# A change to a kernel

A Trainium2 kernel in raw Bass. Each change is traced through the code before it is run; then its result is given, and at the end why.

## The inputs

The reference program's inputs, by name, type and shape:

~~~text
x: float32 [8, 512, 32, 32]
L0_conv_Wq: float32 [512, 512]
L0_conv_bq: float32 [512]
L0_conv_Wk: float32 [512, 512]
L0_conv_bk: float32 [512]
L0_conv_Wv: float32 [512, 512]
L0_conv_bv: float32 [512]
L1_conv_weight: float32 [512, 512, 3, 3]
L1_conv_bias: float32 [512]
L1_conv_mask_weight: float32 [512]
L1_conv_filter: float32 [512, 1]
~~~

## The kernel

This version passes the check below. Parts that the changes do not touch are left out, as marked.

~~~python
from contextlib import ExitStack
import concourse.bass as bass
from concourse import mybir
F32 = mybir.dt.float32
F16 = mybir.dt.float16
I32 = mybir.dt.int32
ALU = mybir.AluOpType
ACT = mybir.ActivationFunctionType
AX = mybir.AxisListType
P = 128
B, C, HW = 8, 512, 32
S = HW * HW
NC = C // P
HALF = 512
TOK = 128
D = 64
SEG = C // D
HPI = S // TOK
HPH = HALF // TOK
GRP = 16
WSCALE = 256.0
EPS = 1e-5
ROUND = 12582912.0
MAGIC = float(0x5F3759DF)
UNITS = SEG
MAX_QUOTA = [3, 3, 3, 3, 3, 1, 0, 0]
C_ID, C_GRP, C_ONE, C_IOTA, C_POS, C_END = 0, 128, 256, 320, 352, 384
B_Q, B_K, B_CONV, B_MASKW, B_FILT = 0, 4, 8, 12, 16
class Count:
    def __init__(self, per):
        self.n, self.per, self.i, self.entry = 0, per, None, 0
    def loop(self, i):
        self.i, self.entry = i, self.n
    def done(self, passes):
        assert self.n - self.entry == self.per, (self.n - self.entry, self.per)
        self.i, self.n = None, self.entry + self.per * passes
    def value(self):
        return self.n if self.i is None else self.i * self.per + self.n
# ... lines 39 to 50 left out
def build(nc, x, wqT, wkT, wvT, chan, bv, wc, const, out):
    x_img = x.rearrange("b (c p) s -> b p c s", p=P)
    out_img = out.rearrange("b (c p) s -> b p c s", p=P)
    x1 = nc.dram_tensor("x1_scratch", (B, C, S), F32, kind="Internal").ap()
    x1_img = x1.rearrange("b (c p) s -> b p c s", p=P)
    top = ExitStack()
    with top:
        def sem(name):
            return top.enter_context(nc.semaphore(name))
        def sb(stack, name, shape, dt):
            return stack.enter_context(nc.sbuf_tensor(name, shape, dt))
        cst = sb(top, "cst", [P, C_END], F32)
        prm = sb(top, "prm", [P, 20], F32)
# ... lines 64 to 69 left out
        rstd = sb(top, "rstd", [P, NC], F32)
        nbias = sb(top, "nbias", [P, NC], F32)
# ... lines 72 to 74 left out
        bank = [top.enter_context(nc.psum_tensor(f"bank{k}", [P, 512], F32)) for k in range(8)]
# ... lines 76 to 78 left out
        qk_bank = bank[7]
        s_const = sem("const_loaded")
        s_stat = sem("stat_step")
        s_passed = sem("passed")
        s1 = {n: sem(n) for n in (
            "w_loaded0", "w_loaded1", "w_hi_done", "w_split", "x_loaded", "xr_loaded0", "xr_loaded1", "kb_clear", "xn_ready", "xn_hi", "xn_split",
            "qk_ready", "qk_out", "qk_hi", "qk_split", "qk_moved", "ring_full", "ring_free",
            "min_done", "shift_sent", "shift_row", "scores_full", "exp_done", "pv_done", "sum0", "sum1",
            "recip_done", "o_done", "resid_done", "x1_stored", "value_out")}
        def statistics(dve, xin, step):
            def chain(ins):
                ins.then_inc(s_stat, 1)
                step.n += 1
            def sync():
                dve.wait_ge(s_stat, step.value())
            def moments(c):
                for k in range(2):
                    chain(dve.bn_stats(bn[:, c, k], xin[:, c, k * 512:(k + 1) * 512]))
            def aggregate():
                sync()
                dve.sem_inc(s_passed, 1)
                for c in range(NC):
                    chain(dve.bn_aggr(mv[:, c], bn[:, c]))
# ... lines 102 to 129 left out
        STAT_STEPS = 2 * NC + NC + 3 + 3 + 12 + 1
        STAT_AGG = 3 * NC
        STAT_DEV = STAT_AGG + 3
        def statistics_sum(pe, dst, k):
            if k == 0:
                return pe.matmul(dst[:, 0:2 * NC], grp, mv[:].rearrange("p c k -> p (c k)"),
                                 start=True, stop=True)
            return pe.matmul(dst[:, 0:NC], grp, dm[:], start=True, stop=True)
# ... lines 138 to 163 left out
        PER_RING = HPI * (16 + 1 + 1) + 2 * HPH + 2
        def tokens(s):
            return s // HPH, slice((s % HPH) * TOK, (s % HPH + 1) * TOK)
        st1.close()
        st2 = top.enter_context(ExitStack())
        cw_hi = sb(st2, "cw_hi", [P, 9, NC, C], F16)
        cw_lo = sb(st2, "cw_lo", [P, 9, NC, C], F16)
        cstage = sb(st2, "cstage", [P, 2, NC, C], F32)
        PW = HW + 2
        xc = sb(st2, "xc", [P, 2, NC, S], F32)
        xn2 = sb(st2, "xn2", [P, NC, S], F32)
        msk = sb(st2, "msk", [P, S], F32)
        pad_hi = sb(st2, "pad_hi", [P, 2, NC, PW, PW], F16)
        pad_lo = sb(st2, "pad_lo", [P, 2, NC, PW, PW], F16)
        rows = sb(st2, "rows", [P, NC, HW], F32)
        cols = sb(st2, "cols", [P, NC, HW], F32)
        wrow = sb(st2, "wrow", [P, NC, HW], F32)
        wcol = sb(st2, "wcol", [P, NC, HW], F32)
        mxy = sb(st2, "mxy", [P, 4, NC], F32)
        mwf = sb(st2, "mwf", [P, NC], F32)
        y_sb = sb(st2, "y_sb", [P, 2, 512], F32)
        s2 = {n: sem(n) for n in (
            "cw_loaded0", "cw_loaded1", "cw_hi_done", "cw_split", "pad_clear", "xc_loaded0", "xc_loaded1", "mask_step", "pad_ready", "sum2_full", "sum2_free",
            "conv_full", "conv_free", "y_out", "y_done", "y_stored0", "y_stored1")}
        MASK_STEPS = 3 * NC + 3 + 3 + 1 + 2 + 3 + 6 + 1 + 5 * NC
        block = top.enter_context(nc.Block())
        @block.sync
        def _(sp):
            sp.dma_start(cst[:], const).then_inc(s_const, 16)
            sp.dma_start(prm[:], chan).then_inc(s_const, 16)
            sp.dma_start(bv_row[:], bv.partition_broadcast(P)).then_inc(s_const, 16)
            sp.dma_start(xs[:], x_img[0]).then_inc(s1["x_loaded"], 16)
# ... lines 196 to 199 left out
            sp.dma_start(xr[:, 0], x_img[0][:, :, 0:HALF]).then_inc(s1["xr_loaded0"], 16)
            def move_qk(which, t, half, first=False):
                sp.wait_ge(s1["qk_split"], 2 + 8 * t + 4 * (which + 1))
                if not first:
# ... lines 204 to 217 left out
            def store_x1(t, img, half):
                sp.wait_ge(s1["resid_done"], 1 + 4 * (t + 1))
                sp.sem_inc(s_passed, 1)
                sp.dma_start(x1_img[img][:, :, half * HALF:(half + 1) * HALF], xr[:, half]).then_inc(s1["x1_stored"], 16)
# ... lines 222 to 245 left out
            sp.sem_inc(s1["x1_stored"], 16)
# ... lines 247 to 257 left out
            store_x1(2 * B - 1, B - 1, 1)
            sp.wait_ge(s1["x1_stored"], 16 + 16 * 2 * B)
            for k in range(9):
                if k >= 2:
                    sp.wait_ge(s2["cw_split"], k - 1)
                sp.dma_start(cstage[:, k % 2], wc[k].rearrange("(c p) n -> p c n", p=P)).then_inc(s2[f"cw_loaded{k % 2}"], 16)
            with sp.Fori(0, B // 2) as j:
                for b in range(2):
                    img = j * 2 + b
                    sp.wait_ge(s2["y_done"], 1 + img * 8)
                    sp.dma_start(xc[:, b], x1_img[img]).then_inc(s2[f"xc_loaded{b}"], 16)
        @block.tensor
        def _(pe):
            ring = Count(PER_RING)
            def take():
                pe.wait_ge(s1["ring_free"], ring.value() + 1)
                dst = v_ring[ring.n % 2]
                ring.n += 1
                return dst
            def stat_item(img, k):
                dst = take()
                pe.wait_ge(s_stat, img * STAT_STEPS + (STAT_AGG, STAT_DEV)[k])
                statistics_sum(pe, dst, k).then_inc(s1["ring_full"], 1)
            def project_qk(t, half, which, j):
                w = 1 - which
# ... lines 283 to 309 left out
            def den_item(h, par):
                dst = take()
                pe.wait_ge(s1["sum0"], 7 + 7 * (h + 1))
                pe.matmul(dst[0:D, :], ones, psum_acc[:, par, 0], start=True, stop=True)
                pe.wait_ge(s1["sum1"], 7 + 7 * (h + 1))
                pe.matmul(dst[D:P, :], ones, psum_acc[:, par, 1], start=True, stop=True).then_inc(s1["ring_full"], 1)
# ... lines 316 to 398 left out
            pe.sem_inc(s2["conv_full"], 9)
            with pe.Fori(0, B // 2) as j:
                for b in range(2):
                    img = j * 2 + b
                    for k in range(2):
                        pe.wait_ge(s2["sum2_free"], img * 2 + k + 1)
                        pe.wait_ge(s_stat, STAT_STEPS * B + img * STAT_STEPS + (STAT_AGG, STAT_DEV)[k])
                        statistics_sum(pe, qk_bank, k).then_inc(s2["sum2_full"], 1)
                    pe.wait_ge(s2["cw_split"], 9)
                    pe.wait_ge(s2["pad_ready"], img + 1)
                    for k in range(8):
                        co, hf = k // 2, k % 2
                        pe.wait_ge(s2["conv_free"], img * 8 + k + 1)
                        steps = [(tap, c, a, v) for tap in range(9) for c in range(NC) for a, v in
                                 ((cw_hi, pad_hi), (cw_hi, pad_lo), (cw_lo, pad_hi))]
                        for n, (tap, c, a, v) in enumerate(steps):
                            ky, kx = tap // 3, tap % 3
                            r0 = hf * (HW // 2) + ky
                            mm = pe.matmul(bank[k % 4][:].rearrange("p (r q) -> p r q", q=HW),
                                           a[:, tap, c, co * P:(co + 1) * P],
                                           v[:, b, c, r0:r0 + HW // 2, kx:kx + HW],
                                           start=(n == 0), stop=(n == len(steps) - 1))
                        mm.then_inc(s2["conv_full"], 1)
        @block.scalar
        def _(act):
            def normed(img, half, c):
                k = 4 * half + c
                act.wait_ge(s_stat, (img + 1) * STAT_STEPS)
                act.wait_ge(s1["xn_split"], img * 8 + k + 1)
                act.activation(xn32[:, c % 2], xs[:, c, half * HALF:(half + 1) * HALF], ACT.Identity,
                               bias=nbias[:, c:c + 1], scale=rstd[:, c:c + 1]).then_inc(s1["xn_ready"], 1)
            def qk_evacuate(t, which, j):
                act.wait_ge(s1["qk_ready"], 8 * t + 4 * which + j + 1)
                act.wait_ge(s1["qk_split"], 8 * t + 4 * which + j + 1)
                col = (B_K, B_Q)[which] + j
                act.activation(qk32[:, j % 2], qk_bank[:], ACT.Identity, bias=prm[:, col:col + 1],
                               scale=1.0 / WSCALE).then_inc(s1["qk_out"], 1)
            def exp_tile(h, u, e):
                act.wait_ge(s1["scores_full"], 16 * h + 2 * u + e + 1)
                act.wait_ge(s1["pv_done"], 16 * h + 2 * u + e + 1)
                act.wait_ge(s1[f"sum{e}"], 7 * h + (u + 4 if u < 4 else 7 + max(u - 4, 1)))
                act.activation(prob[:, (2 * u + e) % 8], sc_bank[(2 * u + e) % 4][:], ACT.Exp,
                               scale=float(D) ** -0.5).then_inc(s1["exp_done"], 1)
            def slot(img, s, more=True):
                h = img * HPI + s
                t = img * 2 + s // HPH
                r = s % HPH
                for u in range(UNITS):
                    exp_tile(h, u, 0)
                    exp_tile(h, u, 1)
                    if r < 2 and u % 2 and (s < HPH or more):
                        qk_evacuate(t + 1, r, u // 2)
                    if s == 3 and more and 1 <= u < 5:
                        normed(img + 1, 0, u - 1)
                    if s == 4 and more and u < 4:
                        normed(img + 1, 1, u)
            act.sem_inc(s1["exp_done"], 4)
            act.sem_inc(s1["qk_out"], 1)
            act.wait_ge(s_const, 48)
            for half in range(2):
                for c in range(NC):
# ... lines 460 to 470 left out
            act.sem_inc(s2["conv_free"], 4)
            act.sem_inc(s2["y_stored0"], 16)
            act.sem_inc(s2["y_stored1"], 16)
            with act.Fori(0, B // 2) as j:
                for b in range(2):
                    img = j * 2 + b
                    for k in range(8):
                        act.wait_ge(s2["conv_full"], 9 + img * 8 + k + 1)
                        act.wait_ge(s2[f"y_stored{k % 2}"], 16 + img * 64 + 16 * (k // 2))
                        act.activation(y_sb[:, k % 2], bank[k % 4][:], ACT.Identity,
                                       bias=prm[:, B_CONV + k // 2:B_CONV + k // 2 + 1],
                                       scale=1.0 / WSCALE).then_inc(s2["y_out"], 1)
                        act.wait_ge(s2["y_out"], img * 8 + k + 1)
                        act.sem_inc(s2["conv_free"], 1)
                        act.wait_ge(s2["y_done"], 9 + img * 8 + k + 1)
                        act.dma_start(out_img[img][:, k // 2, (k % 2) * 512:(k % 2 + 1) * 512],
                                      y_sb[:, k % 2]).then_inc(s2[f"y_stored{k % 2}"], 16)
            for k in range(2):
                act.wait_ge(s2[f"y_stored{k}"], 16 + 16 * 4 * B)
        @block.gpsimd
        def _(pool):
            def add_tile(h, s, kc):
                pool.wait_ge(s1["exp_done"], 4 + 16 * h + 2 * kc + 2)
                acc = psum_acc[:, s % 2, 1]
                pool.wait_ge(s1["sum1"], 7 + 7 * h + kc - 1)
                in0 = prob[:, 1] if kc == 1 else acc
                nc.gpsimd.tensor_tensor(acc, in0, prob[:, (2 * kc + 1) % 8], ALU.add).then_inc(s1["sum1"], 1)
            def residual(h, s):
                half, tok = tokens(s)
                pool.wait_ge(s1["o_done"], 1 + h + 1)
                o_v = o_sb[:].rearrange("p (j t) -> p j t", t=TOK)
                nc.gpsimd.tensor_tensor(xr[:, half, :, tok], xr[:, half, :, tok], o_v, ALU.add)\
                    .then_inc(s1["resid_done"], 1)
            def slot(img, s, prev=True):
                h = img * HPI + s
                for u in range(UNITS):
                    if u == 0 and prev:
                        add_tile(h - 1, (s - 1) % HPI, SEG - 1)
                    if u >= 2:
                        add_tile(h, s, u - 1)
                    if u == 2 and prev:
                        if s % HPH == 1:
                            pool.wait_ge(s1[f"xr_loaded{s // HPH}"], 16 * (img + 1))
                        residual(h - 1, (s - 1) % HPI)
            nc.gpsimd.memset(k_b[D:P], 0.0).then_inc(s1["kb_clear"], 1)
            nc.gpsimd.memset(q_b[D:P], 0.0).then_inc(s1["kb_clear"], 1)
            pool.wait_ge(s1["kb_clear"], 2)
            nc.gpsimd.memset(k_b[D:D + 1], 8.0).then_inc(s1["kb_clear"], 4)
            pool.sem_inc(s1["sum1"], 7)
            pool.sem_inc(s1["resid_done"], 1)
            slot(0, 0, prev=False)
            with pool.Fori(0, B - 1) as i:
                for s in range(1, HPI):
                    slot(i, s)
                slot(i + 1, 0)
            for s in range(1, HPI):
                slot(B - 1, s)
            add_tile(B * HPI - 1, HPI - 1, SEG - 1)
            residual(B * HPI - 1, HPI - 1)
            pool.wait_ge(s1["x1_stored"], 16 + 16 * 2 * B)
            nc.gpsimd.memset(pad_lo[:], 0.0).then_inc(s2["pad_clear"], 1)
            pool.sem_inc(s2["y_done"], 9)
            with pool.Fori(0, B // 2) as j:
                for b in range(2):
                    img = j * 2 + b
                    pool.wait_ge(s2[f"xc_loaded{b}"], 16 * (j + 1))
                    for k in range(8):
                        co, hf = k // 2, k % 2
                        pool.wait_ge(s2["y_out"], img * 8 + k + 1)
                        nc.gpsimd.tensor_tensor(y_sb[:, k % 2], y_sb[:, k % 2],
                                                xc[:, b, co, hf * 512:(hf + 1) * 512], ALU.add)\
                            .then_inc(s2["y_done"], 1)
        @block.vector
        def _(dve):
            ring = Count(PER_RING)
            step = Count(STAT_STEPS)
            def item():
                dve.wait_ge(s1["ring_full"], ring.value() + 1)
                src = v_ring[ring.n % 2]
                ring.n += 1
                return src
# ... lines 552 to 568 left out
            def add_tile(h, s, kc):
                dve.wait_ge(s1["exp_done"], 4 + 16 * h + 2 * kc + 1)
                acc = psum_acc[:, s % 2, 0]
                dve.wait_ge(s1["sum0"], 7 + 7 * h + kc - 1)
                in0 = prob[:, 0] if kc == 1 else acc
                dve.tensor_tensor(acc, in0, prob[:, (2 * kc) % 8], ALU.add).then_inc(s1["sum0"], 1)
# ... lines 575 to 597 left out
            def den_item(h, s):
                src = item()
                dve.wait_ge(s1["resid_done"], h + 1)
                dve.reciprocal(o_sb[:], src[:]).then_inc(s1["ring_free"], 1)
                dve.wait_ge(s1["ring_free"], 2 + ring.value())
                dve.wait_ge(s1["pv_done"], 8 + 16 * (h + 1))
                dve.tensor_tensor(o_sb[:], pv_bank[:], o_sb[:], ALU.mult).then_inc(s1["o_done"], 1)
# ... lines 605 to 693 left out
            den_item(B * HPI - 1, HPI - 1)
            dve.wait_ge(s1["x1_stored"], 16 + 16 * 2 * B)
            dve.sem_inc(s2["sum2_free"], 1)
            dve.memset(pad_hi[:], 0.0).then_inc(s2["pad_clear"], 1)
            for k in range(9):
                dve.wait_ge(s2[f"cw_loaded{k % 2}"], 16 * (k // 2 + 1))
                hi, lo = (t_[:, k].rearrange("p c n -> p (c n)") for t_ in (cw_hi, cw_lo))
                src = cstage[:, k % 2].rearrange("p c n -> p (c n)")
                dve.tensor_scalar(hi, src, WSCALE, None, ALU.mult).then_inc(s2["cw_hi_done"], 1)
                dve.wait_ge(s2["cw_hi_done"], k + 1)
                dve.scalar_tensor_tensor(out=lo, in0=src, scalar=WSCALE, in1=hi,
                                         op0=ALU.mult, op1=ALU.subtract).then_inc(s2["cw_split"], 1)
            dve.wait_ge(s2["pad_clear"], 2)
            dve.tensor_scalar(mwf[:], prm[:, B_FILT:B_FILT + NC], 1.0, None, ALU.is_equal).then_inc(s2["mask_step"], 1)
            dve.wait_ge(s2["mask_step"], 1)
            dve.tensor_tensor(mwf[:], mwf[:], prm[:, B_MASKW:B_MASKW + NC], ALU.mult).then_inc(s2["mask_step"], 1)
            mstep = Count(2 * MASK_STEPS)
            mstep.n = 2
            step.per = 2 * STAT_STEPS
            def chain(ins):
                ins.then_inc(s2["mask_step"], 1)
                mstep.n += 1
            def sync():
                dve.wait_ge(s2["mask_step"], mstep.value())
            iota = cst[:, C_IOTA:C_IOTA + HW].unsqueeze(1).broadcast_to([P, NC, HW])
            place = cst[:, C_POS:C_POS + HW].unsqueeze(1).broadcast_to([P, NC, HW])
            def over_hw(v):
                return v.unsqueeze(2).broadcast_to([P, NC, HW])
            with dve.Fori(0, B // 2) as j:
                step.loop(j)
                mstep.loop(j)
                for b in range(2):
                    img = j * 2 + b
                    dve.wait_ge(s2[f"xc_loaded{b}"], 16 * (j + 1))
                    moments, aggregate, centre, finish = statistics(dve, xc[:, b], step)
                    for c in range(NC):
                        moments(c)
                    aggregate()
                    for k, part in enumerate((centre, finish)):
                        dve.wait_ge(s2["sum2_full"], img * 2 + k + 1)
                        part(qk_bank)
                        dve.wait_ge(s_stat, step.value())
                        dve.sem_inc(s2["sum2_free"], 1)
                    for c in range(NC):
                        chain(dve.tensor_scalar(xn2[:, c], xc[:, b, c], rstd[:, c:c + 1], nbias[:, c:c + 1],
                                                ALU.mult, ALU.add))
                    sync()
                    for c in range(NC):
                        v = xn2[:, c].rearrange("p (h w) -> p h w", w=HW)
                        chain(dve.tensor_reduce(rows[:, c], v, AX.X, ALU.add))
                        chain(dve.tensor_reduce(cols[:, c], v.rearrange("p h w -> p w h"), AX.X, ALU.add))
                    sync()
                    chain(dve.tensor_tensor(wrow[:], rows[:], iota, ALU.mult))
                    chain(dve.tensor_tensor(wcol[:], cols[:], iota, ALU.mult))
                    chain(dve.tensor_reduce(mxy[:, 2], rows[:], AX.X, ALU.add))
                    sync()
                    chain(dve.tensor_reduce(mxy[:, 0], wrow[:], AX.X, ALU.add))
                    chain(dve.tensor_reduce(mxy[:, 1], wcol[:], AX.X, ALU.add))
                    chain(dve.tensor_scalar(mxy[:, 2], mxy[:, 2], 1e-9, None, ALU.max))
                    sync()
                    chain(dve.reciprocal(mxy[:, 3], mxy[:, 2]))
                    sync()
                    for a in range(2):
                        chain(dve.tensor_tensor(mxy[:, a], mxy[:, a], mxy[:, 3], ALU.mult))
                    sync()
                    chain(dve.tensor_scalar(mxy[:, 0:2], mxy[:, 0:2], 1.0, float(HW), ALU.max, ALU.min))
                    sync()
                    chain(dve.tensor_scalar(mxy[:, 0:2], mxy[:, 0:2], ROUND, ROUND, ALU.add, ALU.subtract))
                    sync()
                    chain(dve.tensor_scalar(mxy[:, 0:2], mxy[:, 0:2], 2.0 / (HW - 1), -1.0 - 2.0 / (HW - 1),
                                            ALU.mult, ALU.add))
                    sync()
                    for a, w in enumerate((wrow, wcol)):
                        chain(dve.tensor_tensor(w[:], place, over_hw(mxy[:, a]), ALU.subtract))
                    sync()
                    for w in (wrow, wcol):
                        chain(dve.scalar_tensor_tensor(out=w[:], in0=w[:], scalar=-1.0, in1=w[:],
                                                       op0=ALU.mult, op1=ALU.max))
                    sync()
                    for w in (wrow, wcol):
                        chain(dve.tensor_tensor(w[:], w[:], over_hw(mwf[:]), ALU.mult))
                    sync()
                    chain(dve.tensor_scalar(wrow[:], wrow[:], -1.0, 1.0, ALU.mult, ALU.add))
                    dve.wait_ge(s2["conv_full"], 1 + img * 8)
                    for c in range(NC):
                        sync()
                        m3 = msk[:].rearrange("p (h w) -> p h w", w=HW)
                        chain(dve.tensor_tensor(m3, wrow[:, c].unsqueeze(2).broadcast_to([P, HW, HW]),
                                                wcol[:, c].unsqueeze(1).broadcast_to([P, HW, HW]), ALU.subtract))
                        sync()
                        chain(dve.scalar_tensor_tensor(out=msk[:], in0=msk[:], scalar=-1.0, in1=xn2[:, c],
                                                       op0=ALU.max, op1=ALU.mult))
                        sync()
                        chain(dve.tensor_scalar(msk[:], msk[:], 0.0, None, ALU.max))
                        sync()
                        inner = (slice(None), b, c, slice(1, HW + 1), slice(1, HW + 1))
                        chain(dve.tensor_copy(pad_hi[inner], m3))
                        sync()
                        chain(dve.tensor_tensor(pad_lo[inner], m3, pad_hi[inner], ALU.subtract))
                    sync()
                    dve.sem_inc(s2["pad_ready"], 1)
            step.done(B // 2)
            mstep.done(B // 2)
_INS = ["x", "wqT", "wkT", "wvT", "chan", "bv", "wc", "const"]
# ... lines 798 to 805 left out
def kernel(**inputs):
# ... lines 807 to 824 left out
    args = [nc.dram_tensor(k, arrays[k].shape, mybir.dt.from_np(arrays[k].dtype), kind="ExternalInput").ap()
            for k in _INS]
    out = nc.dram_tensor("out", (B, C, S), F32, kind="ExternalOutput").ap()
# ... lines 828 to 831 left out
~~~

## The check

Each version is built for the chip and then run in the instruction-level simulator with its race detector on. The run must end, and the outputs must be finite and agree with the reference within bounds. A version can fail by a data race, a semaphore race, a deadlock, NaN or inf, wrong values, a read of memory that it has not written, or a refusal by the build. The simulator fills memory that was never written with NaN and refuses most reads of bytes that still belong to an earlier tile.

## Change 1, to the kernel above

~~~diff
--- before.py
+++ after.py
@@ -166,26 +166,40 @@
             return s // HPH, slice((s % HPH) * TOK, (s % HPH + 1) * TOK)
         st1.close()
         st2 = top.enter_context(ExitStack())
-        cw_hi = sb(st2, "cw_hi", [P, 9, NC, C], F16)
-        cw_lo = sb(st2, "cw_lo", [P, 9, NC, C], F16)
-        cstage = sb(st2, "cstage", [P, 2, NC, C], F32)
         PW = HW + 2
-        xc = sb(st2, "xc", [P, 2, NC, S], F32)
-        xn2 = sb(st2, "xn2", [P, NC, S], F32)
-        msk = sb(st2, "msk", [P, S], F32)
-        pad_hi = sb(st2, "pad_hi", [P, 2, NC, PW, PW], F16)
-        pad_lo = sb(st2, "pad_lo", [P, 2, NC, PW, PW], F16)
+        PAIR = HW // 2
+        u_hi = sb(st2, "u_hi", [P, 4, 3, NC, C], F16)
+        u_lo = sb(st2, "u_lo", [P, 4, 3, NC, C], F16)
+        xo = sb(st2, "xo", [P, 2, NC, S], F32)
+        r_pad = sb(st2, "r_pad", [P, NC, PW, PW], F32)
+        v_hi = sb(st2, "v_hi", [P, 4, NC, PW, PAIR], F16)
+        v_lo = sb(st2, "v_lo", [P, 4, NC, PW, PAIR], F16)
+        v32 = sb(st2, "v32", [P, NC * PW * PAIR], F32)
+        g_mid = sb(st2, "g_mid", [P, NC, C], F32)
         rows = sb(st2, "rows", [P, NC, HW], F32)
         cols = sb(st2, "cols", [P, NC, HW], F32)
         wrow = sb(st2, "wrow", [P, NC, HW], F32)
         wcol = sb(st2, "wcol", [P, NC, HW], F32)
         mxy = sb(st2, "mxy", [P, 4, NC], F32)
         mwf = sb(st2, "mwf", [P, NC], F32)
-        y_sb = sb(st2, "y_sb", [P, 2, 512], F32)
+        g_row = [xo[:, 1, 0:2].rearrange("p a (b n) -> p (a b) n", n=C), g_mid[:],
+                 xo[:, 1, 2:4].rearrange("p a (b n) -> p (a b) n", n=C)]
+        v32_v = v32[:].rearrange("p (c h w) -> p c h w", c=NC, w=PAIR)
+        mask_v = v32[:, 0:2 * S].rearrange("p (a h w) -> p a h w", a=2, w=HW)
+        xo_pair = xo[:].rearrange("p b c (n two) -> p b c n two", two=2)
         s2 = {n: sem(n) for n in (
-            "cw_loaded0", "cw_loaded1", "cw_hi_done", "cw_split", "pad_clear", "xc_loaded0", "xc_loaded1", "mask_step", "pad_ready", "sum2_full", "sum2_free",
-            "conv_full", "conv_free", "y_out", "y_done", "y_stored0", "y_stored1")}
-        MASK_STEPS = 3 * NC + 3 + 3 + 1 + 2 + 3 + 6 + 1 + 5 * NC
+            "g_loaded0", "g_loaded1", "g_loaded2", "g_mixed", "u_cast", "u_split", "pad_clear", "x_in0", "x_in1",
+            "sum2_full", "sum2_free", "mask_step", "tables", "r_normed", "bias_in", "mask_out", "mask_used",
+            "relu_done", "v_made", "v_cast", "v_split", "conv_full", "conv_free", "y_stored0", "y_stored1")}
+        MASK_STEPS = 2 * NC + 3 + 3 + 1 + 2 + 3 + 6 + 1
+        U_ORDER = (0, 3, 2, 1)
+        GROUPS = 4 * NC
+        READS = (1, 2, 2, 1)
+        IMG_READS = NC * sum(READS)
+        def reads_to(pos, co):
+            if pos < 0:
+                return co + 1
+            return 4 + NC * sum(READS[:pos]) + READS[pos] * (co + 1)
         block = top.enter_context(nc.Block())
         @block.sync
         def _(sp):
@@ -257,15 +271,34 @@
                 slot(B - 1, s, nxt=s < HPI - 1, more=False)
             store_x1(2 * B - 1, B - 1, 1)
             sp.wait_ge(s1["x1_stored"], 16 + 16 * 2 * B)
-            for k in range(9):
-                if k >= 2:
-                    sp.wait_ge(s2["cw_split"], k - 1)
-                sp.dma_start(cstage[:, k % 2], wc[k].rearrange("(c p) n -> p c n", p=P)).then_inc(s2[f"cw_loaded{k % 2}"], 16)
-            with sp.Fori(0, B // 2) as j:
+            sp.dma_start(xo[:, 0], x1_img[0]).then_inc(s2["x_in0"], 16)
+            for ky in range(3):
+                for kx in (0, 2, 1):
+                    if ky > 0:
+                        if kx == 1:
+                            sp.wait_ge(s2["g_mixed"], 3 * ky)
+                        else:
+                            sp.wait_ge(s2["u_split"], 4 * ky)
+                            sp.wait_ge(s2["u_cast"], 4 * ky)
+                    sp.dma_start(g_row[kx], wc[3 * ky + kx].rearrange("(c p) n -> p c n", p=P))\
+                        .then_inc(s2[f"g_loaded{kx}"], 16)
+            sp.wait_ge(s2["u_split"], 12)
+            sp.wait_ge(s2["g_mixed"], 9)
+            sp.dma_start(xo[:, 1], x1_img[1]).then_inc(s2["x_in1"], 16)
+            def store_image(img, b, load):
+                for co in range(NC):
+                    sp.wait_ge(s2["conv_free"], IMG_READS * img + reads_to(3, co))
+                    sp.dma_start(out_img[img][:, co], xo[:, b, co]).then_inc(s2[f"y_stored{b}"], 16)
+                if load is not None:
+                    sp.wait_ge(s2[f"y_stored{b}"], 16 * NC * load)
+                    sp.dma_start(xo[:, b], x1_img[img + 2]).then_inc(s2[f"x_in{b}"], 16)
+            with sp.Fori(0, B // 2 - 1) as j:
                 for b in range(2):
-                    img = j * 2 + b
-                    sp.wait_ge(s2["y_done"], 1 + img * 8)
-                    sp.dma_start(xc[:, b], x1_img[img]).then_inc(s2[f"xc_loaded{b}"], 16)
+                    store_image(j * 2 + b, b, j + 1)
+            for b in range(2):
+                store_image(B - 2 + b, b, None)
+            for b in range(2):
+                sp.wait_ge(s2[f"y_stored{b}"], 16 * NC * (B // 2))
         @block.tensor
         def _(pe):
             ring = Count(PER_RING)
@@ -396,29 +429,32 @@
             weigh(B * HPI - 1, HPI - 1, SEG - 1)
             den_item(B * HPI - 1, 1)
             pe.wait_ge(s1["o_done"], B * HPI + 1)
-            pe.sem_inc(s2["conv_full"], 9)
-            with pe.Fori(0, B // 2) as j:
-                for b in range(2):
-                    img = j * 2 + b
-                    for k in range(2):
-                        pe.wait_ge(s2["sum2_free"], img * 2 + k + 1)
-                        pe.wait_ge(s_stat, STAT_STEPS * B + img * STAT_STEPS + (STAT_AGG, STAT_DEV)[k])
-                        statistics_sum(pe, qk_bank, k).then_inc(s2["sum2_full"], 1)
-                    pe.wait_ge(s2["cw_split"], 9)
-                    pe.wait_ge(s2["pad_ready"], img + 1)
-                    for k in range(8):
-                        co, hf = k // 2, k % 2
-                        pe.wait_ge(s2["conv_free"], img * 8 + k + 1)
-                        steps = [(tap, c, a, v) for tap in range(9) for c in range(NC) for a, v in
-                                 ((cw_hi, pad_hi), (cw_hi, pad_lo), (cw_lo, pad_hi))]
-                        for n, (tap, c, a, v) in enumerate(steps):
-                            ky, kx = tap // 3, tap % 3
-                            r0 = hf * (HW // 2) + ky
-                            mm = pe.matmul(bank[k % 4][:].rearrange("p (r q) -> p r q", q=HW),
-                                           a[:, tap, c, co * P:(co + 1) * P],
-                                           v[:, b, c, r0:r0 + HW // 2, kx:kx + HW],
+            pe.sem_inc(s2["conv_full"], GROUPS)
+            def stat2(img, k):
+                pe.wait_ge(s2["sum2_free"], img * 2 + k + 1)
+                pe.wait_ge(s_stat, STAT_STEPS * B + img * STAT_STEPS + (STAT_AGG, STAT_DEV)[k])
+                statistics_sum(pe, qk_bank, k).then_inc(s2["sum2_full"], 1)
+            def convolve(img, more=True):
+                for pos in range(4):
+                    pe.wait_ge(s2["u_split"], 9 if pos == 0 else 12)
+                    pe.wait_ge(s2["v_split"], img * 4 + pos + 2)
+                    for co in range(NC):
+                        pe.wait_ge(s2["conv_free"], IMG_READS * img + reads_to(pos - 1, co))
+                        steps = [(ky, c, u, v) for ky in range(3) for c in range(NC) for u, v in
+                                 ((u_hi, v_hi), (u_hi, v_lo), (u_lo, v_hi))]
+                        for n, (ky, c, u, v) in enumerate(steps):
+                            mm = pe.matmul(bank[co][:].rearrange("p (h w) -> p h w", w=PAIR),
+                                           u[:, pos, ky, c, co * P:(co + 1) * P],
+                                           v[:, pos, c, ky:ky + HW, :],
                                            start=(n == 0), stop=(n == len(steps) - 1))
                         mm.then_inc(s2["conv_full"], 1)
+                        if more and pos * NC + co in (3, 4):
+                            stat2(img + 1, pos * NC + co - 3)
+            stat2(0, 0)
+            stat2(0, 1)
+            with pe.Fori(0, B - 1) as i:
+                convolve(i)
+            convolve(B - 1, more=False)
         @block.scalar
         def _(act):
             def normed(img, half, c):
@@ -468,25 +504,57 @@
                 slot(i + 1, 0)
             for s in range(1, HPI):
                 slot(B - 1, s, more=False)
-            act.sem_inc(s2["conv_free"], 4)
-            act.sem_inc(s2["y_stored0"], 16)
-            act.sem_inc(s2["y_stored1"], 16)
-            with act.Fori(0, B // 2) as j:
+            act.wait_ge(s1["x1_stored"], 16 + 16 * 2 * B)
+            def cast_filters(ky):
+                for k, pos in enumerate(U_ORDER):
+                    if pos in (0, 3):
+                        act.wait_ge(s2[f"g_loaded{0 if pos == 0 else 2}"], 16 * (ky + 1))
+                    else:
+                        act.wait_ge(s2["g_mixed"], 3 * ky + k)
+                    act.activation(u_hi[:, pos, ky], g_row[2 if pos in (2, 3) else 0], ACT.Copy,
+                                   scale=WSCALE if pos in (0, 3) else WSCALE / 2).then_inc(s2["u_cast"], 1)
+            def norm_image(img, b):
+                act.wait_ge(s_stat, STAT_STEPS * B + (img + 1) * STAT_STEPS)
+                act.wait_ge(s2["v_made"], 4 * img + 1)
+                for c in range(NC):
+                    act.activation(r_pad[:, c, 1:HW + 1, 1:HW + 1], xo[:, b, c].rearrange("p (h w) -> p h w", w=HW),
+                                   ACT.Identity, bias=nbias[:, c:c + 1], scale=rstd[:, c:c + 1])\
+                        .then_inc(s2["r_normed"], 1)
+                act.wait_ge(s2["r_normed"], 4 * img + 4)
+                act.sem_inc(s_passed, 1)
+                for c in range(NC):
+                    act.activation(xo[:, b, c], xo[:, b, c], ACT.Identity, bias=prm[:, B_CONV + c:B_CONV + c + 1],
+                                   scale=1.0).then_inc(s2["bias_in"], 1)
+            def relu(img, c):
+                act.wait_ge(s2["mask_used"], 4 * img + c + 1)
+                act.activation(r_pad[:, c, 1:HW + 1, 1:HW + 1], r_pad[:, c, 1:HW + 1, 1:HW + 1], ACT.Relu)\
+                    .then_inc(s2["relu_done"], 1)
+            def cast_v(img, pos):
+                act.wait_ge(s2["v_made"], 4 * img + pos + 2)
+                act.wait_ge(s2["conv_full"], GROUPS * img + NC * (pos + 1))
+                act.activation(v_hi[:, pos], v32_v, ACT.Copy).then_inc(s2["v_cast"], 1)
+            def prepare(img, b):
+                norm_image(img, b)
+                for c in range(NC):
+                    relu(img, c)
+                for pos in range(3):
+                    cast_v(img, pos)
+            cast_filters(0)
+            norm_image(0, 0)
+            cast_filters(1)
+            for c in range(NC):
+                relu(0, c)
+            cast_v(0, 0)
+            cast_filters(2)
+            cast_v(0, 1)
+            cast_v(0, 2)
+            with act.Fori(0, B // 2 - 1) as j:
                 for b in range(2):
-                    img = j * 2 + b
-                    for k in range(8):
-                        act.wait_ge(s2["conv_full"], 9 + img * 8 + k + 1)
-                        act.wait_ge(s2[f"y_stored{k % 2}"], 16 + img * 64 + 16 * (k // 2))
-                        act.activation(y_sb[:, k % 2], bank[k % 4][:], ACT.Identity,
-                                       bias=prm[:, B_CONV + k // 2:B_CONV + k // 2 + 1],
-                                       scale=1.0 / WSCALE).then_inc(s2["y_out"], 1)
-                        act.wait_ge(s2["y_out"], img * 8 + k + 1)
-                        act.sem_inc(s2["conv_free"], 1)
-                        act.wait_ge(s2["y_done"], 9 + img * 8 + k + 1)
-                        act.dma_start(out_img[img][:, k // 2, (k % 2) * 512:(k % 2 + 1) * 512],
-                                      y_sb[:, k % 2]).then_inc(s2[f"y_stored{k % 2}"], 16)
-            for k in range(2):
-                act.wait_ge(s2[f"y_stored{k}"], 16 + 16 * 4 * B)
+                    cast_v(j * 2 + b, 3)
+                    prepare(j * 2 + b + 1, 1 - b)
+            cast_v(B - 2, 3)
+            prepare(B - 1, 1)
+            cast_v(B - 1, 3)
         @block.gpsimd
         def _(pool):
             def add_tile(h, s, kc):
@@ -528,18 +596,32 @@
             add_tile(B * HPI - 1, HPI - 1, SEG - 1)
             residual(B * HPI - 1, HPI - 1)
             pool.wait_ge(s1["x1_stored"], 16 + 16 * 2 * B)
-            nc.gpsimd.memset(pad_lo[:], 0.0).then_inc(s2["pad_clear"], 1)
-            pool.sem_inc(s2["y_done"], 9)
-            with pool.Fori(0, B // 2) as j:
-                for b in range(2):
-                    img = j * 2 + b
-                    pool.wait_ge(s2[f"xc_loaded{b}"], 16 * (j + 1))
-                    for k in range(8):
-                        co, hf = k // 2, k % 2
-                        pool.wait_ge(s2["y_out"], img * 8 + k + 1)
-                        nc.gpsimd.tensor_tensor(y_sb[:, k % 2], y_sb[:, k % 2],
-                                                xc[:, b, co, hf * 512:(hf + 1) * 512], ALU.add)\
-                            .then_inc(s2["y_done"], 1)
+            nc.gpsimd.memset(r_pad[:], 0.0).then_inc(s2["pad_clear"], 1)
+            def mix_filters(ky):
+                pool.wait_ge(s2["g_loaded2"], 16 * (ky + 1))
+                pool.wait_ge(s2["u_split"], 4 * ky + 1)
+                nc.gpsimd.tensor_tensor(g_row[0], g_row[0], g_row[2], ALU.add).then_inc(s2["g_mixed"], 1)
+                pool.wait_ge(s2["g_loaded1"], 16 * (ky + 1))
+                pool.wait_ge(s2["u_split"], 4 * ky + 2)
+                pool.wait_ge(s2["g_mixed"], 3 * ky + 1)
+                nc.gpsimd.tensor_tensor(g_row[2], g_row[0], g_row[1], ALU.subtract).then_inc(s2["g_mixed"], 1)
+                pool.wait_ge(s2["g_mixed"], 3 * ky + 2)
+                nc.gpsimd.tensor_tensor(g_row[0], g_row[0], g_row[1], ALU.add).then_inc(s2["g_mixed"], 1)
+            def mask_image(img):
+                pool.wait_ge(s2["tables"], img + 1)
+                pool.wait_ge(s2["v_split"], 4 * img + 1)
+                for c in range(NC):
+                    if c >= 2:
+                        pool.wait_ge(s2["mask_used"], 4 * img + c - 1)
+                    nc.gpsimd.tensor_tensor(mask_v[:, c % 2], wrow[:, c].unsqueeze(2).broadcast_to([P, HW, HW]),
+                                            wcol[:, c].unsqueeze(1).broadcast_to([P, HW, HW]), ALU.subtract)\
+                        .then_inc(s2["mask_out"], 1)
+            mix_filters(0)
+            mask_image(0)
+            mix_filters(1)
+            mix_filters(2)
+            with pool.Fori(1, B) as i:
+                mask_image(i)
         @block.vector
         def _(dve):
             ring = Count(PER_RING)
@@ -693,22 +775,10 @@
             add_tile(B * HPI - 1, HPI - 1, SEG - 1)
             den_item(B * HPI - 1, HPI - 1)
             dve.wait_ge(s1["x1_stored"], 16 + 16 * 2 * B)
-            dve.sem_inc(s2["sum2_free"], 1)
-            dve.memset(pad_hi[:], 0.0).then_inc(s2["pad_clear"], 1)
-            for k in range(9):
-                dve.wait_ge(s2[f"cw_loaded{k % 2}"], 16 * (k // 2 + 1))
-                hi, lo = (t_[:, k].rearrange("p c n -> p (c n)") for t_ in (cw_hi, cw_lo))
-                src = cstage[:, k % 2].rearrange("p c n -> p (c n)")
-                dve.tensor_scalar(hi, src, WSCALE, None, ALU.mult).then_inc(s2["cw_hi_done"], 1)
-                dve.wait_ge(s2["cw_hi_done"], k + 1)
-                dve.scalar_tensor_tensor(out=lo, in0=src, scalar=WSCALE, in1=hi,
-                                         op0=ALU.mult, op1=ALU.subtract).then_inc(s2["cw_split"], 1)
-            dve.wait_ge(s2["pad_clear"], 2)
-            dve.tensor_scalar(mwf[:], prm[:, B_FILT:B_FILT + NC], 1.0, None, ALU.is_equal).then_inc(s2["mask_step"], 1)
-            dve.wait_ge(s2["mask_step"], 1)
-            dve.tensor_tensor(mwf[:], mwf[:], prm[:, B_MASKW:B_MASKW + NC], ALU.mult).then_inc(s2["mask_step"], 1)
+            for name, credit in (("sum2_free", 1), ("v_made", 1), ("v_split", 1), ("conv_free", 4)):
+                dve.sem_inc(s2[name], credit)
             mstep = Count(2 * MASK_STEPS)
-            mstep.n = 2
+            mstep.n = 0
             step.per = 2 * STAT_STEPS
             def chain(ins):
                 ins.then_inc(s2["mask_step"], 1)
@@ -719,81 +789,143 @@
             place = cst[:, C_POS:C_POS + HW].unsqueeze(1).broadcast_to([P, NC, HW])
             def over_hw(v):
                 return v.unsqueeze(2).broadcast_to([P, NC, HW])
-            with dve.Fori(0, B // 2) as j:
+            def split_filters(ky):
+                for k, pos in enumerate(U_ORDER):
+                    dve.wait_ge(s2["u_cast"], 4 * ky + k + 1)
+                    dve.scalar_tensor_tensor(out=u_lo[:, pos, ky], in0=g_row[2 if pos in (2, 3) else 0],
+                                             scalar=WSCALE if pos in (0, 3) else WSCALE / 2,
+                                             in1=u_hi[:, pos, ky], op0=ALU.mult, op1=ALU.subtract)\
+                        .then_inc(s2["u_split"], 1)
+            def moments2(img, b, loads):
+                dve.wait_ge(s2[f"x_in{b}"], 16 * loads)
+                moments, aggregate, _, _ = statistics(dve, xo[:, b], step)
+                for c in range(NC):
+                    moments(c)
+                aggregate()
+            def group_sum(img, k):
+                dve.wait_ge(s2["sum2_full"], img * 2 + k + 1)
+                (centre, finish)[k](qk_bank)
+                dve.wait_ge(s_stat, step.value())
+                dve.sem_inc(s2["sum2_free"], 1)
+            def sums(img):
+                dve.wait_ge(s2["r_normed"], 4 * img + 4)
+                dve.sem_inc(s_passed, 1)
+                for c in range(NC):
+                    v = r_pad[:, c, 1:HW + 1, 1:HW + 1]
+                    chain(dve.tensor_reduce(rows[:, c], v, AX.X, ALU.add))
+                    chain(dve.tensor_reduce(cols[:, c], v.rearrange("p h w -> p w h"), AX.X, ALU.add))
+            def make_tables():
+                sync()
+                chain(dve.tensor_tensor(wrow[:], rows[:], iota, ALU.mult))
+                chain(dve.tensor_tensor(wcol[:], cols[:], iota, ALU.mult))
+                chain(dve.tensor_reduce(mxy[:, 2], rows[:], AX.X, ALU.add))
+                sync()
+                chain(dve.tensor_reduce(mxy[:, 0], wrow[:], AX.X, ALU.add))
+                chain(dve.tensor_reduce(mxy[:, 1], wcol[:], AX.X, ALU.add))
+                chain(dve.tensor_scalar(mxy[:, 2], mxy[:, 2], 1e-9, None, ALU.max))
+                sync()
+                chain(dve.reciprocal(mxy[:, 3], mxy[:, 2]))
+                sync()
+                for a in range(2):
+                    chain(dve.tensor_tensor(mxy[:, a], mxy[:, a], mxy[:, 3], ALU.mult))
+                sync()
+                chain(dve.tensor_scalar(mxy[:, 0:2], mxy[:, 0:2], 1.0, float(HW), ALU.max, ALU.min))
+                sync()
+                chain(dve.tensor_scalar(mxy[:, 0:2], mxy[:, 0:2], ROUND, ROUND, ALU.add, ALU.subtract))
+                sync()
+                chain(dve.tensor_scalar(mxy[:, 0:2], mxy[:, 0:2], 2.0 / (HW - 1), -1.0 - 2.0 / (HW - 1),
+                                        ALU.mult, ALU.add))
+                sync()
+                for a, w in enumerate((wrow, wcol)):
+                    chain(dve.tensor_tensor(w[:], place, over_hw(mxy[:, a]), ALU.subtract))
+                sync()
+                for w in (wrow, wcol):
+                    chain(dve.scalar_tensor_tensor(out=w[:], in0=w[:], scalar=-1.0, in1=w[:],
+                                                   op0=ALU.mult, op1=ALU.max))
+                sync()
+                for w in (wrow, wcol):
+                    chain(dve.tensor_tensor(w[:], w[:], over_hw(mwf[:]), ALU.mult))
+                sync()
+                chain(dve.tensor_scalar(wrow[:], wrow[:], -1.0, 1.0, ALU.mult, ALU.add))
+                sync()
+                dve.sem_inc(s2["tables"], 1)
+            def mask_chunk(img, c):
+                dve.wait_ge(s2["mask_out"], 4 * img + c + 1)
+                v = r_pad[:, c, 1:HW + 1, 1:HW + 1]
+                dve.scalar_tensor_tensor(out=v, in0=mask_v[:, c % 2], scalar=-1.0, in1=v,
+                                         op0=ALU.max, op1=ALU.mult).then_inc(s2["mask_used"], 1)
+            def make_v(img, pos):
+                if pos == 0:
+                    dve.wait_ge(s2["relu_done"], 4 * img + 4)
+                a, b, op = ((0, 2, ALU.subtract), (1, 2, ALU.add), (2, 1, ALU.subtract), (1, 3, ALU.subtract))[pos]
+                d = [r_pad[:, :, :, k:k + HW - 1:2] for k in range(4)]
+                dve.tensor_tensor(v32_v, d[a], d[b], op).then_inc(s2["v_made"], 1)
+            def split_v(img, pos):
+                dve.wait_ge(s2["v_cast"], 4 * img + pos + 1)
+                dve.tensor_tensor(v_lo[:, pos], v32_v, v_hi[:, pos], ALU.subtract).then_inc(s2["v_split"], 1)
+            def add_group(img, b, n):
+                pos, co = n // NC, n % NC
+                dve.wait_ge(s2["conv_full"], GROUPS * (img + 1) + n + 1)
+                if pos == 0 and co == 0:
+                    dve.wait_ge(s2["bias_in"], 4 * img + 4)
+                dve.wait_ge(s2["conv_free"], IMG_READS * img + reads_to(pos - 1, co))
+                for odd, factor in (((0, 1),), ((0, 1), (1, 1)), ((0, 1), (1, -1)), ((1, -1),))[pos]:
+                    y = xo_pair[:, b, co, :, odd]
+                    dve.scalar_tensor_tensor(out=y, in0=bank[co][:], scalar=factor / WSCALE, in1=y,
+                                             op0=ALU.mult, op1=ALU.add).then_inc(s2["conv_free"], 1)
+            def image(img, b, loads=None):
+                make_v(img, 3)
+                add_group(img, b, 0)
+                split_v(img, 3)
+                for n in range(1, GROUPS):
+                    add_group(img, b, n)
+                    if loads is None:
+                        continue
+                    if n == 1:
+                        moments2(img + 1, 1 - b, loads)
+                    if n == 3:
+                        group_sum(img + 1, 0)
+                    if n == 4:
+                        group_sum(img + 1, 1)
+                    if n == 5:
+                        sums(img + 1)
+                    if n == 6:
+                        make_tables()
+                    if 7 <= n < 9:
+                        mask_chunk(img + 1, 2 * n - 14)
+                        mask_chunk(img + 1, 2 * n - 13)
+                    if n >= 11 and n < 14:
+                        split_v(img + 1, n - 11)
+                    if n >= 10 and n < 13:
+                        make_v(img + 1, n - 10)
+            dve.tensor_scalar(mwf[:], prm[:, B_FILT:B_FILT + NC], 1.0, None, ALU.is_equal).then_inc(s_passed, 1)
+            moments2(0, 0, 1)
+            split_filters(0)
+            group_sum(0, 0)
+            group_sum(0, 1)
+            dve.wait_ge(s2["pad_clear"], 1)
+            dve.tensor_tensor(mwf[:], mwf[:], prm[:, B_MASKW:B_MASKW + NC], ALU.mult).then_inc(s2["pad_clear"], 1)
+            dve.wait_ge(s2["pad_clear"], 2)
+            sums(0)
+            make_tables()
+            split_filters(1)
+            for c in range(NC):
+                mask_chunk(0, c)
+            make_v(0, 0)
+            split_v(0, 0)
+            split_filters(2)
+            for pos in (1, 2):
+                make_v(0, pos)
+                split_v(0, pos)
+            with dve.Fori(0, B // 2 - 1) as j:
                 step.loop(j)
                 mstep.loop(j)
-                for b in range(2):
-                    img = j * 2 + b
-                    dve.wait_ge(s2[f"xc_loaded{b}"], 16 * (j + 1))
-                    moments, aggregate, centre, finish = statistics(dve, xc[:, b], step)
-                    for c in range(NC):
-                        moments(c)
-                    aggregate()
-                    for k, part in enumerate((centre, finish)):
-                        dve.wait_ge(s2["sum2_full"], img * 2 + k + 1)
-                        part(qk_bank)
-                        dve.wait_ge(s_stat, step.value())
-                        dve.sem_inc(s2["sum2_free"], 1)
-                    for c in range(NC):
-                        chain(dve.tensor_scalar(xn2[:, c], xc[:, b, c], rstd[:, c:c + 1], nbias[:, c:c + 1],
-                                                ALU.mult, ALU.add))
-                    sync()
-                    for c in range(NC):
-                        v = xn2[:, c].rearrange("p (h w) -> p h w", w=HW)
-                        chain(dve.tensor_reduce(rows[:, c], v, AX.X, ALU.add))
-                        chain(dve.tensor_reduce(cols[:, c], v.rearrange("p h w -> p w h"), AX.X, ALU.add))
-                    sync()
-                    chain(dve.tensor_tensor(wrow[:], rows[:], iota, ALU.mult))
-                    chain(dve.tensor_tensor(wcol[:], cols[:], iota, ALU.mult))
-                    chain(dve.tensor_reduce(mxy[:, 2], rows[:], AX.X, ALU.add))
-                    sync()
-                    chain(dve.tensor_reduce(mxy[:, 0], wrow[:], AX.X, ALU.add))
-                    chain(dve.tensor_reduce(mxy[:, 1], wcol[:], AX.X, ALU.add))
-                    chain(dve.tensor_scalar(mxy[:, 2], mxy[:, 2], 1e-9, None, ALU.max))
-                    sync()
-                    chain(dve.reciprocal(mxy[:, 3], mxy[:, 2]))
-                    sync()
-                    for a in range(2):
-                        chain(dve.tensor_tensor(mxy[:, a], mxy[:, a], mxy[:, 3], ALU.mult))
-                    sync()
-                    chain(dve.tensor_scalar(mxy[:, 0:2], mxy[:, 0:2], 1.0, float(HW), ALU.max, ALU.min))
-                    sync()
-                    chain(dve.tensor_scalar(mxy[:, 0:2], mxy[:, 0:2], ROUND, ROUND, ALU.add, ALU.subtract))
-                    sync()
-                    chain(dve.tensor_scalar(mxy[:, 0:2], mxy[:, 0:2], 2.0 / (HW - 1), -1.0 - 2.0 / (HW - 1),
-                                            ALU.mult, ALU.add))
-                    sync()
-                    for a, w in enumerate((wrow, wcol)):
-                        chain(dve.tensor_tensor(w[:], place, over_hw(mxy[:, a]), ALU.subtract))
-                    sync()
-                    for w in (wrow, wcol):
-                        chain(dve.scalar_tensor_tensor(out=w[:], in0=w[:], scalar=-1.0, in1=w[:],
-                                                       op0=ALU.mult, op1=ALU.max))
-                    sync()
-                    for w in (wrow, wcol):
-                        chain(dve.tensor_tensor(w[:], w[:], over_hw(mwf[:]), ALU.mult))
-                    sync()
-                    chain(dve.tensor_scalar(wrow[:], wrow[:], -1.0, 1.0, ALU.mult, ALU.add))
-                    dve.wait_ge(s2["conv_full"], 1 + img * 8)
-                    for c in range(NC):
-                        sync()
-                        m3 = msk[:].rearrange("p (h w) -> p h w", w=HW)
-                        chain(dve.tensor_tensor(m3, wrow[:, c].unsqueeze(2).broadcast_to([P, HW, HW]),
-                                                wcol[:, c].unsqueeze(1).broadcast_to([P, HW, HW]), ALU.subtract))
-                        sync()
-                        chain(dve.scalar_tensor_tensor(out=msk[:], in0=msk[:], scalar=-1.0, in1=xn2[:, c],
-                                                       op0=ALU.max, op1=ALU.mult))
-                        sync()
-                        chain(dve.tensor_scalar(msk[:], msk[:], 0.0, None, ALU.max))
-                        sync()
-                        inner = (slice(None), b, c, slice(1, HW + 1), slice(1, HW + 1))
-                        chain(dve.tensor_copy(pad_hi[inner], m3))
-                        sync()
-                        chain(dve.tensor_tensor(pad_lo[inner], m3, pad_hi[inner], ALU.subtract))
-                    sync()
-                    dve.sem_inc(s2["pad_ready"], 1)
-            step.done(B // 2)
-            mstep.done(B // 2)
+                image(j * 2, 0, j + 1)
+                image(j * 2 + 1, 1, j + 2)
+            step.done(B // 2 - 1)
+            mstep.done(B // 2 - 1)
+            image(B - 2, 0, B // 2)
+            image(B - 1, 1)
 _INS = ["x", "wqT", "wkT", "wvT", "chan", "bv", "wc", "const"]
 def constants(np):
     c = np.zeros((P, C_END), np.float32)
~~~

### Trace

1. Hunks in order.
 - Declarations: `cw_*`, `cstage`, `xc`, `xn2`, `msk`, `pad_*`, `y_sb` go. `u_hi`/`u_lo`, `xo`, `r_pad`, `v_hi`/`v_lo`, `v32`, `g_mid` come. `g_row[0]` and `g_row[2]` alias `xo[:, 1]`; `mask_v` aliases `v32`. New `s2` names, `MASK_STEPS`, `reads_to`.
 - SP: loads `xo[:, 0]`, nine filter taps, `xo[:, 1]`; stores and reloads images.
 - PE: `stat2`, `convolve`, banks 0 to 3 and `qk_bank`.
 - ACT: `cast_filters`, `norm_image`, `relu`, `cast_v`.
 - Pool: memset of `r_pad`, `mix_filters`, `mask_image`.
 - DVE credits: `sum2_free` 1, `v_made` 1, `v_split` 1, `conv_free` 4.
 - DVE body: `split_filters`, `moments2`, `sums`, `make_tables`, `mask_chunk`, `make_v`, `split_v`, `add_group`, `image`.

2. Space. Old st2 bytes that go: 73728 + 16384 + 32768 + 16384 + 4096 + 36992 + 4096 = 184448. New: `u` 98304, `xo` 32768, `r_pad` 18496, `v` 34816, `v32` 8704, `g_mid` 8192, together 201280. The kept small tables add 2128, giving 203408. The Trainium skill gives about 208 KiB usable, leaving about 9,400 bytes for the permanent tensors. The printed `cst` and `prm` take 1616; other top-level tensors are left out, so the total cannot be formed. No refusal is shown.

3. Arithmetic. Are the transforms right? pos 0 uses g0 with d0−d2, pos 1 (g0+g2+g1)/2 with d1+d2, pos 2 (g0+g2−g1)/2 with d2−d1, pos 3 g2 with d1−d3. `add_group` forms y0 = m0+m1+m2 and y1 = m1−m2−m3, the usual two-output form. Slice `k:k + HW - 1:2` at k = 3 covers 3 to 33, inside PW = 34. The bank view is 32 × 16 = 512 fp32, one bank. Values agree.

4. Step counts. `make_tables` chains 3+3+1+2+1+1+1+2+2+2+1 = 19 and `sums` 8, which matches `MASK_STEPS` = 27. One `image` pair per trip gives two sets, matching `2 * MASK_STEPS`. `centre` and `finish` in `group_sum` come from left-out stage-one lines; not guessed.

5. Bank release. PE waits `IMG_READS * img + reads_to(pos - 1, co)`. For img 1, pos 0, co 0 that is 25. Image 0 gives credit 4 + 4 + 8 + 8 = 24 after pos 2, and the pos 3, co 0 read makes 25. The bank is free exactly then. The store of co 3 of image 0 waits for 28 = 4 + 24. Closed.

6. Is ACT's write of `r_pad` in `norm_image(0, 0)` behind Pool's memset? Its own waits, `s_stat` and `v_made`, do not name `pad_clear`. But ACT has already passed `cast_filters(0)`, whose last entry waits `g_mixed >= 3`. Those Pool adds follow the memset, each Q7 core is strict FIFO by the Trainium skill, and an instruction completes only when all eight cores finish. Closed by `act.wait_ge(s2["g_mixed"], 3 * ky + k)`.

7. Prologue, ky = 0. ACT casts pos 0 and pos 3 from loaded rows. DVE splits them, `u_split` reaches 2, Pool does its first add at `u_split >= 1` and its subtract at `u_split >= 2`, then its third op. ACT casts pos 2 and pos 1 at `g_mixed` 2 and 3, and DVE reaches `u_split` 4. SP reloads rows at `u_split >= 4` and `u_cast >= 4`, and the middle row at `g_mixed >= 3`. DVE's group sums meet PE's `stat2(0, 0)` and `stat2(0, 1)`. ACT normalises image 0, DVE runs `sums(0)` and `make_tables()`, and `tables` becomes 1. All of this moves.

8. What comes next on each engine? The orders as written are these.
 - Pool: `mix_filters(0)`, `mask_image(0)`, `mix_filters(1)`, `mix_filters(2)`.
 - ACT: `cast_filters(0)`, `norm_image(0, 0)`, `cast_filters(1)`, then `relu(0, c)`.
 - DVE: `make_tables()`, `split_filters(1)`, then `mask_chunk(0, c)`.
 Can Pool finish `mask_image(0)` before DVE reaches `mask_chunk`? `tables >= 1` and `v_split >= 1` (credit) hold. c = 0 and c = 1 write both halves of `mask_v`, so `mask_out` is 2. At c = 2 the code says `pool.wait_ge(s2["mask_used"], 4 * img + c - 1)`, that is `mask_used >= 1`. Only `mask_chunk` raises `mask_used`, and it carries no credit in the DVE credit list. Pool stops here until DVE runs `mask_chunk(0, 0)`.

9. Can DVE get there? `split_filters(1)` stands before it and waits `u_cast` for 5, 6, 7, 8. ACT's `cast_filters(1)` gives 5 from `g_loaded0 >= 32` and 6 from `g_loaded2 >= 32`; SP has issued both. For 7, ACT takes pos 2 (k = 2) and waits `g_mixed >= 3 * 1 + 2 = 5`. `g_mixed` is 3 after `mix_filters(0)`; only `mix_filters(1)` raises it to 5, and that follows `mask_image(0)` on Pool.

10. The cycle: Pool at `mask_used >= 1` needs DVE past `split_filters(1)`; DVE at `u_cast >= 7` needs ACT; ACT at `g_mixed >= 5` needs Pool past `mask_image(0)`. Is there another source for any of the three? `mask_used` has one producer, `u_cast` one, `g_mixed` one, each later in its own stream. Each engine takes its waits in program order, so nothing skips ahead. No timing avoids it.

11. Remaining places. The steady loop has no `mix_filters`, and there DVE calls `mask_chunk` at n = 7 and 8 straight after `make_tables` at n = 6, with add groups between that need only PE. `cast_v(img, 3)` waits `conv_full >= 16 * (img + 1)`, met by the credit of 16 plus earlier images. The `v32` reuse by `mask_image(img + 1)` waits `v_split >= 4 * (img + 1) + 1`, after `split_v(img, 3)`. Reloading `xo[:, b]` waits for all four stores. These would hold, but are never reached.

12. Weighing. No earlier race or illegal operand is shown on the printed lines. The wait cycle in the prologue, with two mask slots against four chunks and the second filter row placed between, is met on every schedule before any convolution starts. The forecast is that the run stops with Pool, ACT and DVE waiting on each other, and PE and SP behind them.

Verdict before the run: it deadlocks (chance of passing: 3 in 100).

### Result

The version deadlocked.

~~~text
DeadlockException: Deadlock detected!
simulate(): machine quiescent with 25 timeline(s) still parked — deadlock:
  core 0 I-10134: parked on SemWait { wait: SyncWait { sync_type: semaphore, id: 138, ant_name: Some("u_cast"), wait_mode: sem_ge_imm, wait_value: Some(7), wait_reg: None }, receive_overhead_ns: 7 }
  core 0 I-11142: parked on SemWait { wait: SyncWait { sync_type: semaphore, id: 139, ant_name: Some("u_split"), wait_mode: sem_ge_imm, wait_value: Some(9), wait_reg: None }, receive_overhead_ns: 12 }
  core 0 I-282: parked on SemWait { wait: SyncWait { sync_type: semaphore, id: 139, ant_name: Some("u_split"), wait_mode: sem_ge_imm, wait_value: Some(8), wait_reg: None }, receive_overhead_ns: 0 }
[cut]
~~~

## Trying a fix

Step 10 found this cycle. The message shows its DVE side, `u_cast` at 7; `u_split` 9 is PE's first convolution wait and `u_split` 8 is SP's third-row reload. Pool must run `mix_filters(1)` before `mask_image(0)`; `mix_filters(2)` stays behind it.

~~~diff
--- before.py
+++ after.py
@@ -618,6 +618,6 @@
                         .then_inc(s2["mask_out"], 1)
             mix_filters(0)
+            mix_filters(1)
             mask_image(0)
-            mix_filters(1)
             mix_filters(2)
             with pool.Fori(1, B) as i:
~~~

`mix_filters(1)` needs `u_split` 5 and 6, which DVE reaches before any mask chunk, so `g_mixed` reaches 6 and `u_cast` 8. `mask_image(0)` then alternates with `mask_chunk`, and the third row meets `split_filters(2)` behind it. No count or byte changes. The risk is a race or wrong value that the stop hid, chiefly the `r_pad` memset against `norm_image`, or the space reuse later. The recounted steady loop holds. Chance of passing: 80 in 100.

The patched version failed with a data race.

~~~text
RaceCondition: Single-core race (core 0)
WRITE(v32) without proper synchronization with prior op READ(v32) which is DVE instruction #2510, but this WRITE is only synchronized with DVE instructions through #2509.
Prior Instruction I-10159 : DVE TensorTensor wait:S[v_cast]>=2 out=[dt.float16@v_lo_set+2176:[[8704, 128], [1, 2176]]] in=[dt.float32@v32_set:[[2176, 128], [1, 2176]], dt.float16@v_hi_set+2176:[[8704, 128], [1, 2176]]] op=AluOpType.subtract  update:S[v_split]++1
Current Instruction I-10160 : DVE TensorTensor out=[dt.float32@v32_set:[[2176, 128], [1, 2176]]] in=[dt.float32@r_pad_set+2:[[4624, 128], [34, 136], [2, 16]], dt.float32@r_pad_set+1:[[4624, 128], [34, 136], [2, 16]]] op=AluOpType.subtract  update:S[v_made]++1
~~~

### A second try, on top of the first

The first fault is gone: DVE is past the mask chunks and the third filter row. Another fault, which it hid, shows. I-10159, waiting `v_cast` 2, is `split_v(0, 1)` and reads `v32`. I-10160 is `make_v(0, 2)`, which overwrites `v32` with no wait. The change's `make_v` relies on program order alone for pos 1 to 3. With the credit of 1 and four splits an image, `v_split` is 4 * img + pos + 1 once the split before `make_v(img, pos)` is done. That wait belongs in `make_v`, so it also covers the calls in `image`: `make_v(img, 3)` at its top and the ones straight after `split_v` at n = 11 and 12. For pos 0 it asks for `split_v(img - 1, 3)`, or for image 0 the credit.

~~~diff
--- before.py
+++ after.py
@@ -860,4 +860,5 @@
                 a, b, op = ((0, 2, ALU.subtract), (1, 2, ALU.add), (2, 1, ALU.subtract), (1, 3, ALU.subtract))[pos]
                 d = [r_pad[:, :, :, k:k + HW - 1:2] for k in range(4)]
+                dve.wait_ge(s2["v_split"], 4 * img + pos + 1)
                 dve.tensor_tensor(v32_v, d[a], d[b], op).then_inc(s2["v_made"], 1)
             def split_v(img, pos):
~~~

Every split that the new wait counts stands earlier in DVE's own stream, so it cannot close a cycle, and `split_v` itself waited for ACT's cast, so that read of `v32` is covered too. Credits and totals stay. What may still hide is a race in the convolution or steady loop, which no run has reached, such as the interleaved `xo_pair` writes, or a wrong value there. The recounted bank, mask and store waits hold. Chance of passing: 77 in 100.

The patched version passed the check.

The run confirms both edits together; it was simulated, not run on a chip. The patch cures both faults. Given up: `mask_image(0)` starting before the second filter row, and `make_v` starting before the split ends. "program order alone for pos 1 to 3" is false for `make_v(0, 1)`: `split_filters(2)`, through `g_mixed` 8, already ordered it. "which no run has reached" is unproven for the convolution: PE's first waits could already hold. "The recounted steady loop holds" in the first try is false: the unordered `make_v` calls stand in `image` too. "Pool must run `mix_filters(1)` before `mask_image(0)`" is too strong: putting `split_filters(1)` behind DVE's first mask chunks would also break the cycle (not run).

## Why change 1 failed

The first rule comes from the code: each engine takes its waits in stream order, so streams that each wait on a value raised only later in the next one never move. Before the change no engine had to mix filter rows between masks: DVE split all nine taps first and then made the masks itself.

The second rule comes from the check: an overwrite by a compute instruction has to be ordered by a wait or an explicit drain after an earlier instruction's last read of the bytes, even when both are DVE compute instructions. `v32` is one buffer for all four positions, so each `make_v` has to wait for the split of the position before it. The old code put `sync()` between the steps on `msk`, its single scratch. For pos 0 the waits through `mask_image` and `relu_done` already gave that order; the added wait is redundant there.

A chip would hang on the first fault too (not run): the cycle lies in the semaphore values, and the Trainium skill names an unsatisfiable set of waits as a cause of kernel hangs. For the second fault the runs show only that the check refuses the overwrite; whether a chip would give wrong values there was not run.

The trace in hindsight. The forecast of a deadlock was right. Steps 8 to 10 decided it, and their three waits recount. The byte sums in step 2, the 19 and 27 of step 4 and the 25 and 28 of step 5 recount as well. The runs settle step 2's open space total, since the program was built and simulated. Step 4's `centre` and `finish` rested on left-out lines, and step 11 on code that the deadlocked run did not reach.

The trace missed the second fault. Step 11 looked at the reuse of `v32` by `mask_image(img + 1)` and judged the remaining places sound, but did not look at `make_v` overwriting `v32` after the preceding `split_v`. The first try's run showed that the check refuses this, and the patched version passed with a wait there.

To carry over. When a set-up stage is interleaved by hand over several engines, write each stream's order side by side and, for every wait inside a block that needs a consumer's reply (here two mask slots for four chunks), check that the consumer reaches its reply without needing a block placed later on the waiting engine. Then, for each slot that is reused, find the wait or explicit drain that orders every overwrite after the last read, also when both are on one engine.
